# A change to a kernel

A Trainium2 kernel in raw Bass. Each change is traced through the code before it is run; then its result is given, and at the end why.

## The inputs

From the reference program:

~~~python
kernel_name = 'mk_vit_tower_cls_d1_tok_img256_r4_d1f86f'
~~~

The reference program's inputs, by name, type and shape:

~~~text
x: float32 [64, 64, 64, 1]
cls_tok: float32 [1, 1, 64]
L0_tok_p_w: float32 [3, 32]
L0_tok_p_b: float32 [32]
L0_tok_fw1: float32 [4, 32, 32, 12, 12, 2]
L0_tok_fw2: float32 [4, 32, 32, 12, 12, 2]
L0_tok_w_w: float32 [4, 32, 32]
L0_tok_w_b: float32 [4, 32]
L0_tok_bn_g: float32 [4, 32]
L0_tok_bn_b: float32 [4, 32]
L0_tok_q_w: float32 [32, 1]
L0_tok_q_b: float32 [1]
L0_attn_kln_weight: float32 [8, 1, 8]
L0_attn_kln_bias: float32 [8, 1, 8]
L0_attn_vln_weight: float32 [8, 1, 8]
L0_attn_vln_bias: float32 [8, 1, 8]
L0_ffn_router_w: float32 [8, 64]
L0_ffn_w1: float32 [8, 64, 64]
L0_ffn_b1: float32 [8, 64]
L0_ffn_w2: float32 [8, 64, 64]
L0_ffn_b2: float32 [8, 64]
~~~

## The kernel

This version passes the check below. Parts that the changes do not touch are left out, as marked.

~~~python
import numpy as np
import concourse.bass as bass
from concourse import mybir
from contextlib import ExitStack
BATCH, SIDE, CHANNELS, LAYERS = 64, 64, 32, 4
KX_HALF, KY = 12, 12
KX = 2 * KX_HALF
KYH = KY // 2
POSITIONS = SIDE * SIDE
SAMPLES = BATCH * POSITIONS
QUAD = 4
QUADS = BATCH // QUAD
FEATURE_ROWS = 3
FEATURED = 28
PASSES = LAYERS - 1
# ... lines 16 to 18 left out
DIM = HEADS * HEAD_DIM
# ... lines 20 to 31 left out
    for half in range(2):
# ... lines 33 to 37 left out
    for half in range(2):
# ... lines 39 to 65 left out
def shape_tables():
# ... lines 67 to 71 left out
    average = (p[:, None] % 32 == p[None, :] % 32).astype(np.float32) / QUAD
# ... lines 73 to 88 left out
def tower_kernel(nc, images, p_rows, p_cols, mode_w, conv_w, conv_t, layer_cols, q_cols, cls_tok, head_rows,
# ... lines 90 to 104 left out
    with ctx:
        def sem(name):
            return ctx.enter_context(nc.semaphore(name))
        def sems(name, n=2):
            return [sem(f"{name}{i}") for i in range(n)]
# ... lines 110 to 114 left out
        ps = ctx.enter_context(nc.psum_tensor("ps", [128, 8, 512], fp32))
        view = lambda at, n: arena[:, at:at + n]
        A_MODES = 0
        A_RING = A_MODES + BATCH * KY * KX_HALF
        A_OUT = A_RING + HELD * 768
        A_P = A_OUT + 2 * POSITIONS
        A_G = A_P + POSITIONS
# ... lines 122 to 125 left out
        half = lambda tile, h: tile[:, 2048 * h:2048 * h + 2048]
# ... lines 127 to 141 left out
        part = view(A_OUT + POSITIONS, 48 * CHANNELS).rearrange("p (k c) -> p k c", c=CHANNELS)
# ... lines 143 to 166 left out
        ident, average, image_of = masks[:, 0:128], masks[:, 128:256], masks[:, 256:288]
# ... lines 168 to 180 left out
        energy = take(3 * KY + 2)
        sums_oo, sums_ox = energy[:, 0:KY], energy[:, KY:3 * KY]
        lone_energy, other_energy = energy[:, 3 * KY:3 * KY + 1], energy[:, 3 * KY + 1:3 * KY + 2]
        energy_w, weighed = take(3 * KY + 2), take(3 * KY + 2)
# ... lines 185 to 188 left out
        cols2, pair_sums = take(2), take(2)
        (x2_sum, m_sum, w01, zero_sum, r1, r2, r3, mean, var, root, inv, t2, t4, qp, q4, qbias, eps_col,
# ... lines 191 to 194 left out
        expconv = take(FEATURED * CHANNELS)
        mode_q = take(32)
        hrows = take(256)
# ... lines 198 to 204 stand in the diff
        layer_in = sem("layer_in")
        tables_in, late_in, zeroed, grids_in = sem("tables_in"), sem("late_in"), sem("zeroed"), sem("grids_in")
# ... lines 207 to 210 left out
        spread_full_0, spread_ev_0 = sem("first_full"), sems("first_ev")
        first_st = sem("first_st")
        feats_zero, f_in = sem("feats_zero"), sems("f_in", FEATS)
        modes_st, last_st, late_st = sems("modes_st"), sem("last_st"), sem("late_st")
        w_in, signed = sems("w_in", KY), sem("signed")
        mix_full, mix_ev, mix_sq = sem("mix_full"), sem("mix_ev"), sem("mix_sq")
        x2_full, x2_ev = sem("x2_full"), sem("x2_ev")
        kx_turned, pads_zero = sem("kx_turned"), sem("pads_zero")
        ix_full, ix_ev, ix_st = sem("ix_full"), sems("ix_ev"), sems("ix_st", 4)
        late_half = sem("late_half")
        cols_ready, cols_full, var_ready, root_ready = (sem("cols_ready"), sem("cols_full"), sem("var_ready"),
                                                        sem("root_ready"))
        norm_ready = sem("norm_ready")
        ld = [sems("ld_a"), sems("ld_b")]
        g_in, g_first = sems("g_in", 3), sems("g_first")
        map_st = sems("map_st")
        turn_done = sem("turn_done")
        a_full, a_free = sems("a_full"), sems("a_free")
# ... lines 229 to 235 left out
        kl_in, xl_full, xl_ev, xl_st, gl_in = sem("kl_in"), sem("xl_full"), sem("xl_ev"), sem("xl_st"), sems("gl_in")
        stream_in, fin_full = sems("stream_in", 7), sem("fin_full")
        bank_full, bank_ev, line_st = sem("bank_full"), sem("bank_ev"), sems("line_st")
# ... lines 239 to 244 left out
        top[0] = A_P
# ... lines 246 to 253 left out
        assert top[0] <= A_P
        h1, n2 = kk, vk
        outt = view(A_P + 4 * COLS, 2048 + 128)
# ... lines 257 to 280 left out
        job_full = sems("job_full")
        job_ev = sems("job_ev")
# ... lines 283 to 289 left out
        stored = sem("stored")
# ... lines 291 to 296 left out
        tok_st = sems("tok_st", len(GROUPS))
# ... lines 298 to 302 left out
        def wait_full(eng, k):
            eng.wait_ge(job_full[k % 2], k // 2 + 1)
        def wait_evacuated(eng, k):
            eng.wait_ge(job_ev[k % 2], k // 2 + 1)
# ... lines 307 to 331 left out
        def sync_tokens(sp):
            o = as_slots(dev)
            for i in range(2):
                sp.wait_ge(out_ready, i + 1)
                for e in range(2):
                    sp.dma_start(out[32 * i + e:32 * i + 32:2, 1:TOKENS, :].rearrange("s t d -> t s d"),
                                 o[64 * e:64 * e + 64, 16 * i:16 * i + 16, :]).then_inc(stored, 16)
            sp.wait_ge(out_ready, 3)
            sp.dma_start(out[:, 0, :], o[0:BATCH, BATCH // 2, :]).then_inc(stored, 16)
            sp.wait_ge(stored, 80)
# ... lines 342 to 353 left out
        def scalar_tokens(act):
            def evac(k, dst, rows, width):
                wait_full(act, k)
                src = ps[0:rows, bank(k):bank(k) + 4, :].rearrange("p b n -> p (b n)")[:, 0:width]
# ... lines 358 to 376 left out
            def gelu(p):
                for i, (at, n) in enumerate(PARTS[0:2]):
                    k = J_UP + 2 * p + i
                    wait_full(act, k)
                    src = ps[:, bank(k):bank(k) + 4, :].rearrange("p b n -> p (b n)")[:, 0:n]
# ... lines 382 to 397 left out
        def tensor_tokens(pe):
# ... lines 399 to 402 left out
            def turn(k, tiles, source, rows):
# ... lines 404 to 601 left out
        def vector_chain(dve, links):
            def link(ins):
                links[0] += 1
                ins.then_inc(vchain, 1)
                dve.wait_ge(vchain, links[0])
# ... lines 607 to 614 left out
            def masked(k, at):
                wait_full(dve, k)
                src = ps[:, bank(k):bank(k) + 2, :].rearrange("p b (i d) -> p (b i) d", d=DIM)
# ... lines 618 to 645 left out
            def rest(i):
                k, (at, n) = (J_N2T, J_N2T2, J_N2C)[i], PARTS[i]
                dve.wait_ge(n2_high, i + 1)
                src = ps[64:128, bank(k):bank(k) + 4, :].rearrange("p b n -> p (b n)")[:, 0:n]
# ... lines 650 to 655 left out
            for whole, high, low in ((w1, w1h, w1l), (router, rth, rtl)):
                nc.vector.tensor_copy(high, whole).then_inc(parted, 1)
                dve.wait_ge(parted, 1 if whole is w1 else 3)
                nc.vector.tensor_tensor(low, whole, high.bitcast(fp32), ALU.subtract).then_inc(parted, 1)
# ... lines 660 to 725 left out
            for p in range(EXPERTS // 2):
                for j, (at, n) in enumerate(SPREAD):
# ... lines 728 to 730 left out
                    src = ps[:, b:b + 2, :].rearrange("p b n -> p (b n)")[:, 0:n]
# ... lines 732 to 781 left out
        def mode_of(l, u):
            return KY * l + u
        GROUPED = 4 * KYH
        def group_of(l, n):
            return GROUPED * l + n
        def first_half(l):
            return ORDER[l][0] // 8
        LAST_SIX = ((KYH - 1, 0), (KYH - 1, 1), (KYH - 2, 2), (KYH - 2, 3), (KYH - 1, 2), (KYH - 1, 3))
        def place_of(n):
            return divmod(n, 4) if n < GROUPED - 6 else LAST_SIX[n - (GROUPED - 6)]
        def turn_of(p, r):
            return GROUPED - 6 + LAST_SIX.index((p, r)) if (p, r) in LAST_SIX else 4 * p + r
# ... lines 794 to 797 left out
        def mix_order(l):
            groups = list(range(GROUPED)) if l < PASSES else []
            steps = []
            for u in range(KY):
                for turn in range(2):
# ... lines 803 to 829 stand in the diff
            return (256 * (2 * l + 2), (512 + 16 * POOLS) * l + 256)[batch % 2]
        def per_map(l):
            return 128 if l < PASSES - 1 else 32
        def stores(l, n):
            return sum(MOVED * per_map(i) for i in range(l)) + n * per_map(l)
# ... lines 835 to 854 stand in the diff
                                  both[64 * t:64 * t + 64, e, 8 * j:8 * j + 8]).then_inc(stored, 16)
        def first_tile(eng, l, p):
            for n in range(2):
                wait_group(eng, l, turn_of(p, n))
            q = ORDER[l][0]
            for t in range(2):
                for e in range(2):
# ... lines 862 to 867 stand in the diff
            shared = batch == LAST and a > 0
            n = 0
            for t in range(2):
                for j in range(2):
                    for r in range(2):
                        for m in range(2):
                            n += 1
                            if shared and n not in (range(3, 17, 3), range(1, 17, 3), range(2, 17, 3))[part]:
                                continue
                            q = min(ORDER[l][4 * batch + a:4 * batch + a + n_quads])
                            src = stage[batch % 2][64 * t + 32 * j:64 * t + 32 * j + 32, q % 4:q % 4 + n_quads]\
# ... lines 879 to 881 left out
                            eng.dma_start(dst, src).then_inc((modes_st[batch % 2], last_st, late_st)[part], 16)
        def last_tile(eng, t):
            for r in range(4):
                eng.dma_start(g_last[64 * t + r:64 * t + 4 * KY:4], line_d[:, t, r]).then_inc(gl_in[t], 16)
        def spectra_placed(eng, l):
            if l == 0:
                eng.wait_ge(modes_st[0], 256)
                eng.wait_ge(first_st, 256)
            else:
                for s in range(2):
                    eng.wait_ge(modes_st[s], (256 * (1 + 2 * l), (512 + 16 * POOLS) * l)[s])
                eng.wait_ge(last_st, 16 * SPS * l)
                eng.wait_ge(late_st, 16 * ACTS * l)
        block = ctx.enter_context(nc.Block())
        @block.sync
        def _(sp):
            for dst, src in ((img[0:BATCH, :], images), (fy.rearrange("p h n -> p (h n)"), fy_d), (fx, fx_d),
                             (masks, masks_d), (p0, p_rows[0:1, :].broadcast_to([128, 32]))):
                sp.dma_start(dst, src).then_inc(tables_in, 16)
            for j in range(QUAD):
# ... lines 902 to 907 left out
            for u in range(FEATS):
                n = min(FEATURED, BATCH - FEATURED * u)
                for r in range(4):
                    quarter = slice(1024 * r, 1024 * r + 1024)
# ... lines 912 to 917 left out
            for j in range(QUAD):
                for r in range(2):
                    for m in range(2):
                        at = 144 * (2 * r + m)
                        dst = modes_run[64 * m + 32 * r:64 * m + 32 * r + 32, 32:64]\
                            .rearrange("p (q j) t n -> p j q (t n)", j=QUAD)[:, j]
                        sp.dma_start(dst, first_stage[1][32 * j:32 * j + 32, :, at:at + 144]).then_inc(first_st, 16)
            def map_store(l, i, h):
                dst = maps_d[l, ORDER[l][i], :, 2048 * h:2048 * h + 2048]
                if l < PASSES - 1:
                    blocks = dst.rearrange("(g c) (j n) -> j c g n", g=4, j=QUAD)
                    for j in range(QUAD):
                        src = half(h_out(l, i), h)[32 * j:32 * j + 32].rearrange("c (g n) -> c g n", g=4)
                        sp.dma_start(blocks[j], src).then_inc(map_st[i % 2], 16)
                else:
                    sp.dma_start(dst, half(h_out(l, i), h)).then_inc(map_st[i % 2], 16)
            def input_load(l, i, h):
                sp.dma_start(half(h_in(l, i), h), maps_d[l - 1, ORDER[l][i], :, 2048 * h:2048 * h + 2048])\
                  .then_inc(ld[i % 2][h], 16)
            def g_load(l, i):
                q = ORDER[l][i]
                for t in range(2):
                    sp.dma_start(gtile[i % 3][64 * t:64 * t + 4 * KY],
                                 half_d[t, q].rearrange("y r g n -> (y r) g n"))\
                      .then_inc(g_in[i % 3], 16)
            def mix(l):
                for p in range(KYH - 2):
                    store_inverse(sp, l, p, 0)
# ... lines 946 to 965 stand in the diff
                            sp.wait_ge(a_free[pair], set_of(l, "out", i, h) + 1)
                        sp.wait_ge(clipped, quad_of(l, i) + 1)
# ... lines 968 to 972 left out
            for l in range(PASSES):
# ... lines 974 to 977 left out
            def stream_load(k):
                sp.dma_start(stream[slot(k)], maps_d[PASSES - 1, CONSUMED[k]]).then_inc(stream_in[slot(k)], 16)
            for s in range(2):
                sp.wait_ge(map_st[s], stores(PASSES, 0))
            for pair in range(2):
                sp.wait_ge(a_full[pair], PER_PASS * PASSES)
            stream_load(2)
            stream_load(3)
            sp.wait_ge(x2_ev, mode_of(LAYERS - 1, 6) + 1)
            stream_load(4)
            sp.wait_ge(x2_full, mode_of(LAYERS - 1, KY - 1) + 1)
# ... lines 989 to 1004 left out
        def _(pool):
# ... lines 1006 to 1015 left out
            for l in range(LAYERS):
                for j in range(QUAD):
                    pool.dma_start(wbd[l][32 * j:32 * j + 32, 32 * j:32 * j + 32], conv_w[l]).then_inc(layer_in, 16)
                if l == 0:
                    for dst, src in ((fyt.rearrange("p h n -> p (h n)"), fyt_d),
                                     (fx2.rearrange("p r n -> p (r n)"), fx2_d), (ix, ix_d), (iy, iy_d),
                                     (qcols, q_cols)):
                        pool.dma_start(dst, src).then_inc(layer_in, 16)
                pool.dma_start(lcols[l], layer_cols[l]).then_inc(layer_in, 16)
            for j in range(QUAD):
# ... lines 1026 to 1032 left out
            for j in range(QUAD):
                for r in range(2):
                    for m in range(2):
                        at = 144 * (2 * r + m)
                        dst = modes_run[64 * m + 32 * r:64 * m + 32 * r + 32, 0:32]\
                            .rearrange("p (q j) t n -> p j q (t n)", j=QUAD)[:, j]
# ... lines 1039 to 1042 left out
            def place(l, batch):
                parts = ((0, 2), (2, 2)) if batch == LAST else ((0, 4),)
                for a, n_quads in parts:
# ... lines 1046 to 1051 stand in the diff
                for ky in range(HELD, KY):
                    weights(l, ky)
                if l < PASSES:
                    pool.wait_ge(mix_full, mode_of(l, 0) + 1)
                    pool.wait_ge(signed, 2 * (KY * l + HELD))
# ... lines 1057 to 1059 left out
                    pool.wait_ge(pads_zero, 2 * l + 2)
                for ky in range(HELD, KY):
                    negate(l, ky)
# ... lines 1063 to 1068 stand in the diff
                    for ky in range(HELD):
                        weights(l + 1, ky)
                    for ky in range(HELD):
# ... lines 1072 to 1104 left out
        def _(act):
# ... lines 1106 to 1110 left out
            for h in range(2):
                act.wait_ge(part_full, h + 1)
                for ri in range(2):
                    src = ps[0:64, 2 * h:2 * h + 2, 0:384].rearrange("p b (c n) -> p n b c", c=4)
                    last = nc.scalar.copy(part[64 * ri:64 * ri + 64, :, 16 * h:16 * h + 16:2]
                                          .rearrange("p k (b c) -> p k b c", c=4), src[:, 48 * ri:48 * ri + 48])
                last.then_inc(part_a, 1)
            by_run = spect.rearrange("p (a t y k) -> p t y a k", a=4, t=2, y=KYH)
            def spect_part(copy, h):
                src = ps[:, 4 + h, 0:288].rearrange("p (y t a k) -> p t y a k", t=2, a=4, k=KX_HALF)
                for t in range(2):
                    last = copy(by_run[:, t, 3 * h:3 * h + 3], src[:, t])
                return last
            act.wait_ge(spect_full, 1)
            spect_part(nc.scalar.copy, 0).then_inc(spect_a, 1)
            def first_evac(copy, q):
                return copy(first_stage[q // 8][:, q % 8].rearrange("p (r n) -> p r n", r=2),
                            ps[:, 4 + 2 * (q % 2):6 + 2 * (q % 2), 0:288])
            for q in range(0, QUADS, 2):
                act.wait_ge(spread_full_0, q + 1)
                first_evac(nc.scalar.copy, q).then_inc(spread_ev_0[0], 1)
            def mixed_target(l, u):
                if l < PASSES:
# ... lines 1134 to 1136 left out
            def mix(l):
                for what, n, part in mix_order(l):
                    if what == "half" and part:
                        i = mode_of(l, n)
                        act.wait_ge(mix_full, i + 1)
                        if n >= 4 and l < PASSES:
                            act.wait_ge(x2_ev, i - 3)
                            act.wait_ge(kx_turned, 2 * (KYH * l + n // 2 - 1))
# ... lines 1145 to 1157 stand in the diff
            def relu(l, q, h):
                if q >= 2:
                    act.wait_ge(map_st[q % 2], stores(l, q // 2))
                    act.wait_ge(h_turned, 2 * quad_of(l, q - 2) + 2)
                for pair in range(2 if h else 1):
                    act.wait_ge(a_full[pair], set_of(l, "out", q, h) + 1)
                    nc.scalar.activation(half(h_out(l, q), h)[:, 1024 * pair:1024 * pair + 1024],
                                         ps[:, 2 * pair:2 * pair + 2, :].rearrange("p b n -> p (b n)"), ACT.Relu,
                                         bias=shift[l], scale=scale[l]).then_inc(a_free[pair], 1)
            def square(l, q, h):
                for pair in range(2 if h else 1):
                    act.wait_ge(a_full[pair], set_of(l, "next", q, h) + 1)
                    src = ps[:, 2 * pair:2 * pair + 2, :]
                    i = 4 * q + 2 * h + pair
                    nc.scalar.activation(src, src, ACT.Square, accum_out=sums_x2[:, i:i + 1])\
                        .then_inc(a_free[pair], 1)
            def modes_evac(l, q, b):
# ... lines 1175 to 1178 left out
                nc.scalar.copy(stage[batch % 2][:, ORDER[l][q] % 4].rearrange("p (a y k) -> p y a k", a=8, y=KYH)
                               [:, 3 * b:3 * b + 3],
                               ps[:, 4 + b, 0:288].rearrange("p (y a k) -> p y a k", y=3, a=8)).then_inc(xs_ev, 1)
            for l in range(PASSES):
                mix(l)
                act.wait_ge(norm_ready, l + 1)
                for q in range(QUADS + 1):
                    if q < QUADS:
                        relu(l, q, 0)
                    if q:
                        square(l, q - 1, 0)
                    if q < QUADS:
                        relu(l, q, 1)
                    if q:
                        modes_evac(l, q - 1, 0)
# ... lines 1194 to 1199 stand in the diff
            nc.scalar.copy(packed[:, 0:2048], ps[:, 4:8, :].rearrange("p b n -> p (b n)")).then_inc(pm_ev, 1)
            act.wait_ge(pm_full, 2)
            nc.scalar.copy(packed[0:64, 2048:2560], ps[0:64, 4, :]).then_inc(pm_ev, 1)
            act.wait_ge(xl_full, 1)
            act.wait_ge(pm_st, 16 * 6)
            nc.scalar.copy(x_last.rearrange("p (b n) -> p b n", b=2), ps[:, 5:7, 0:384]).then_inc(xl_ev, 1)
# ... lines 1206 to 1208 left out
            for g in range(4):
                act.wait_ge(bank_full, g + 1)
                for rows in (slice(0, 32), slice(64, 96)):
# ... lines 1212 to 1222 left out
        def _(pe):
# ... lines 1224 to 1234 left out
            for ky in range(KY):
                last = nc.tensor.matmul(ps[:, 4 + ky // 6, 48 * (ky % 6):48 * (ky % 6) + 48],
                                        part[:, 4 * ky:4 * ky + 4, :].rearrange("p j c -> p (j c)"), fx,
# ... lines 1238 to 1261 left out
            def mode_products(l, u, turn):
                i, s, p, h = mode_of(l, u), u % 2, u // 2, u % 2
                pe.wait_ge(signed, 2 * mode_of(l, 2 * p + 1) + 2)
                if u >= 2:
                    pe.wait_ge(mix_sq, i - 1)
                for k in range(3 * turn, 3 * turn + 3):
                    for e in range(2):
                        for m in range(2):
                            rows = slice(64 * m, 64 * m + 64)
                            last = nc.tensor.matmul(ps[64 * e:64 * e + 64, 2 * s + m, 0:384]
                                                    .rearrange("p (b k) -> p k b", b=BATCH)[:, k],
                                                    ring[2 * p + e][rows, 6 * h + k, :],
# ... lines 1274 to 1289 stand in the diff
                    pe.wait_ge(kx_turned, 2 * (KYH * l + p) + r // 2 + 1)
                if n == 0:
# ... lines 1292 to 1301 stand in the diff
                    rows = slice(64 * e, 64 * e + 64)
                    last = nc.tensor.matmul(ps[:, b + e, :], ix[rows, :], kxin(l, p)[rows, 512 * c:512 * c + 512],
                                            start=True, stop=True)
# ... lines 1305 to 1311 stand in the diff
                    pe.wait_ge(gam_read, 1)
                else:
# ... lines 1314 to 1316 left out
                for what, n, part in mix_order(l):
                    if what == "half":
                        mode_products(l, n, part)
                    elif what == "inverse":
                        inverse(l, n)
                    elif what == "sums":
                        sums(l)
            def free_pair(l, kind, q, h, pair):
# ... lines 1325 to 1333 stand in the diff
                        rows = slice(32 * r, 32 * r + 32)
                        at = 2048 * h + 512 * x
# ... lines 1336 to 1338 left out
            def out_set(l, q, h):
# ... lines 1340 to 1345 left out
                elif l:
# ... lines 1347 to 1351 left out
                else:
                    u, at = QUAD * q // FEATURED, 128 * (q % (FEATURED // QUAD))
                    pe.wait_ge(conv_exp, 1)
                    pe.wait_ge(f_in[u], 16 * 8)
                    for pair in range(2):
                        free_pair(l, "out", q, h, pair)
                        for g in (2 * pair, 2 * pair + 1):
                            rows = slice(32 * g, 32 * g + 32)
                            nc.tensor.matmul(ps[:, g, :], expconv[rows, at:at + 128],
                                             feats[u][rows, 512 * h:512 * h + 512], start=True, stop=False)
                if h == 0 and q == 0:
                    for parity in range(2):
                        pe.wait_ge(g_first[parity], first_written(l, KYH))
                elif h == 0:
                    pe.wait_ge(g_in[s], tile_use(l, q))
                for i, turn in enumerate(TURNS):
                    if i >= 2:
                        pe.wait_ge(turn_done, 2 * (2 * quad_of(l, q) + h) + i - 1)
                    for n in range(2):
                        for half_x, b in turn:
                            rows = slice(64 * half_x, 64 * half_x + 48)
# ... lines 1373 to 1380 left out
            def y_transform(l, q, yh):
# ... lines 1382 to 1389 left out
                for x in range(4):
                    for r in range(4):
                        rows = slice(32 * r, 32 * r + 32)
                        here = turned[rows, 2048 * yh:2048 * yh + 2048]
                        src = here.rearrange("p (h g n) -> p g h n", h=2, g=4)[:, x]
# ... lines 1395 to 1441 left out
            def last_inverse(c):
                for i, turn in enumerate(TURNS):
                    if i >= 2:
                        pe.wait_ge(turn_done, 4 * QUADS * PASSES + 2 * c + i - 1)
# ... lines 1446 to 1485 left out
        def _(dve):
            links = [0]
            def link(ins):
                links[0] += 1
                ins.then_inc(vchain, 1)
                dve.wait_ge(vchain, links[0])
            tt, ts, stt = nc.vector.tensor_tensor, nc.vector.tensor_scalar, nc.vector.scalar_tensor_tensor
# ... lines 1493 to 1517 left out
            for h in range(2):
                dve.wait_ge(part_full, h + 1)
                for ri in range(2):
                    src = ps[64:128, 2 * h:2 * h + 2, 0:384].rearrange("p b (c n) -> p n b c", c=4)
# ... lines 1522 to 1528 left out
            src = ps[:, 5, 0:288].rearrange("p (y t a k) -> p t y a k", t=2, a=4, k=KX_HALF)
# ... lines 1530 to 1569 left out
            def of_mode(l, u):
                if l < PASSES:
                    return mixed(l, u // 2).rearrange("p (b x) -> p b x", b=BATCH)[:, :, 0:KX]\
                        .rearrange("p b (m h k) -> p h m b k", m=2, h=2)[:, u % 2]
                return last_modes[:, u // 2].rearrange("p (m h k b) -> p h m b k", m=2, h=2, b=BATCH)[:, u % 2]
# ... lines 1575 to 1577 left out
            def pairs_of(l, u, o):
                own, held = scratch(l)
                link(ttr(out=held[0:64, 0], in0=o[0:64, 0], in1=o[0:64, 1], scale=1.0, scalar=0.0, op0=ALU.mult,
                         op1=ALU.add, accum_out=pair_sums[0:64, u:u + 1]))
            def mode_sums(l, u):
                i = mode_of(l, u)
                o = of_mode(l, u)
                b = skip_bank(l, u)
                dve.wait_ge(mix_ev, i + 1)
                dve.wait_ge(x2_full, i + 1)
# ... lines 1588 to 1600 left out
            def first_sums(l):
# ... lines 1602 to 1606 left out
                link(tt(cols2[:, 1:2], m_sum, real, ALU.mult))
                link(ts(t2, m_sum, 1.0 / BATCH, None, ALU.mult))
                link(ts(junk_row, first_row, t2, None, ALU.subtract))
                link(ttr(out=first_row, in0=junk_row, in1=junk_row, scale=1.0, scalar=0.0, op0=ALU.mult, op1=ALU.add,
                         accum_out=zero_sum))
            def squares_of_first(l):
                own, held = scratch(l)
                pairs_of(l, 0, own)
                link(ttr(out=held, in0=own, in1=own, scale=1.0, scalar=0.0, op0=ALU.mult, op1=ALU.add,
                         accum_out=sums_oo[:, 0:1]))
            def turn_kx(l, p):
                if p == 0:
                    dve.wait_ge(pads_zero, 2 * l + 2)
# ... lines 1620 to 1625 stand in the diff
                src = mixed(l, p).rearrange("p (b x) -> p b x", b=BATCH)[:, 32 * j:32 * j + 32]
                dst = kxin(l, p)[:, 1024 * j:1024 * j + 1024].rearrange("p (b o) -> p b o", o=32)
                nc.vector.transpose(dst, src).then_inc(kx_turned, 1)
            def early_sums(l):
                dve.wait_ge(mix_sq, mode_of(l, 1) + 1)
# ... lines 1631 to 1648 left out
            def norm_sums(l):
                dve.wait_ge(mix_sq, mode_of(l, KY - 1) + 1)
                dve.wait_ge(x2_ev, mode_of(l, KY - 1) + 1)
                ttr(out=weighed, in0=energy, in1=energy_w, scale=1.0, scalar=0.0, op0=ALU.mult, op1=ALU.add,
# ... lines 1653 to 1660 stand in the diff
            def norm(l):
                dve.wait_ge(root_ready, l + 1)
                link(nc.vector.reciprocal(inv, root))
                link(tt(scale[l], inv, lcols[l][:, 1:2], ALU.mult))
                link(stt(out=shift[l], in0=scale[l], scalar=t2, in1=lcols[l][:, 2:3], op0=ALU.mult, op1=ALU.add))
# ... lines 1666 to 1680 stand in the diff
                            turn_kx(l, n // 2)
                        if n == 2:
                            first_sums(l)
                        if n == 4:
# ... lines 1685 to 1694 stand in the diff
                        norm(l)
            def relu(l, q):
                if q >= 2:
                    dve.wait_ge(map_st[q % 2], stores(l, q // 2))
                dst = half(h_out(l, q), 0)[:, 1024:2048]
                dve.wait_ge(a_full[1], set_of(l, "out", q, 0) + 1)
                ts(dst, ps[:, 2:4, :].rearrange("p b n -> p (b n)"), scale[l], shift[l], ALU.mult, ALU.add)\
                    .then_inc(a_free[1], 1)
                dve.wait_ge(a_free[1], set_of(l, "out", q, 0) + 1)
                ts(dst, dst, 0.0, None, ALU.max).then_inc(clipped, 1)
            def square(l, q):
# ... lines 1706 to 1709 left out
            def turn_map(l, q, h):
                n = quad_of(l, q)
                for pair in range(2):
                    dve.wait_ge(a_free[pair], set_of(l, "out", q, h) + 1)
                dve.wait_ge(clipped, n + 1)
# ... lines 1715 to 1722 stand in the diff
            def turn_spectra(l, q):
                n = quad_of(l, q)
                dve.wait_ge(y_full, n + 1)
# ... lines 1726 to 1733 stand in the diff
                    nc.vector.transpose(dst, src).then_inc(y_turned, 1)
            for l in range(PASSES):
                mix(l)
                for q in range(QUADS + 1):
                    if q < QUADS:
                        relu(l, q)
                    if q:
                        square(l, q - 1)
# ... lines 1742 to 1747 left out
            ts(q4, qcols[:, 0:1], 1.0 / QUAD, None, ALU.mult).then_inc(q_ready, 1)
            link(ts(mode_q[:, 4:32], image_of[:, 4:32], qp, None, ALU.mult))
            ts(mode_q[:, 0:4].rearrange("p (r e) -> p e r", r=2), image_of[:, 0:4].rearrange("p (e r) -> p e r", e=2), qp,
# ... lines 1751 to 1756 left out
            ts(placed[:, 60:64], image_of[:, 0:4], f1, None, ALU.mult).then_inc(z_ready, 1)
# ... lines 1758 to 1762 left out
def laid_out(x, cls_tok, L0_tok_p_w, L0_tok_p_b, L0_tok_fw1, L0_tok_fw2, L0_tok_w_w, L0_tok_w_b, L0_tok_bn_g,
# ... lines 1764 to 1770 left out
    mode_w = np.stack([f, f[:, :, :, :, :, ::-1]], axis=3).reshape(LAYERS, KY, 128, KX_HALF * 64)
    cols = np.stack([a(L0_tok_w_b), a(L0_tok_bn_g), a(L0_tok_bn_b)], axis=2)
    layer_cols = np.tile(cols, (1, QUAD, 1))
    q_cols = np.stack([np.tile(a(L0_tok_q_w)[:, 0], QUAD), np.tile(a(L0_tok_q_b), 128)], axis=1)
# ... lines 1775 to 1800 left out
~~~

## The check

Each version is built for the chip and then run in the instruction-level simulator with its race detector on. The run must end, and the outputs must be finite and agree with the reference within bounds. A version can fail by a data race, a semaphore race, a deadlock, NaN or inf, wrong values, a read of memory that it has not written, or a refusal by the build. The simulator fills memory that was never written with NaN and refuses most reads of bytes that still belong to an earlier tile.

## Change 1, to the kernel above

~~~diff
--- before.py
+++ after.py
@@ -198,7 +198,7 @@
         stats = take(12 * QUADS)
         gtile = [t.rearrange("p (x n) -> p x n", x=16) for t in (take(2048), *xhalf[0:2])]
         x_pair = [view(at, 4096).rearrange("p (e n) -> p e n", e=2)
-                  for at in (A_G, A_P, A_G, A_P, A_G + 2048, A_P)]
+                  for at in (A_G, A_P, A_G, A_P, A_G + 2048, A_MODES)]
         SCRATCH = top[0]
         top[0] += 4 * SLOTS + 3 * SLOTS * HEADS
         assert top[0] <= ARENA, top[0]
@@ -803,27 +803,32 @@
                     steps.append(("half", u, turn))
                     if 2 * u + turn >= AHEAD and groups:
                         steps.append(("inverse", groups.pop(0), 0))
+                    if turn and u < KY - 1:
+                        steps += [("square", u, 0), ("cross", u, 0)]
             tail = [("inverse", n, 0) for n in groups]
-            return steps + tail[0:1] + [("sums", 0, 0)] + tail[1:2] + [("root", 0, 0)] + tail[2:3] + [("norm", 0, 0)] + tail[3:]
+            last = [("cross", KY - 1, 0), *tail[0:2], ("square", KY - 1, 0), *tail[2:3], ("sums", 0, 0), *tail[3:4],
+                    ("root", 0, 0), *tail[4:5], ("norm", 0, 0), *tail[5:6]]
+            return steps + last
         LAST_GROUPS = GROUPED - AHEAD
-        LAST_BANKS = (6, 4, 2, 6, 4, 6)
-        LAST_BEFORE = (17, None, None, 18, 19, 21)
-        LAST_BY = (0, 0, 1, 0, 1, 0)
+        LAST_BANKS = (0, 6, 4, 0, 6, 4)
+        LAST_BEFORE = (None, 17, None, 18, 19, 20)
+        LAST_BY = (0, 0, 1, 0, 0, 1)
         def inverse_bank(n):
             return 6 if n < LAST_GROUPS else LAST_BANKS[n - LAST_GROUPS]
-        def evac_by(n):
-            return LAST_BY[n - LAST_GROUPS] if n >= LAST_GROUPS else 0 if n % 2 else 1
-        def evac_of(l, n):
-            who = evac_by(n)
-            whole = sum(evac_by(i) == who for i in range(GROUPED))
-            return who, whole * l + sum(evac_by(i) == who for i in range(n + 1))
+        def shared(n):
+            return n < LAST_GROUPS - 1 and n % 2 == 1
+        def copied_by(n, who):
+            return shared(n) or who == (LAST_BY[n - LAST_GROUPS] if n >= LAST_GROUPS else 0)
+        def copies(l, n, who):
+            return sum(copied_by(i, who) for i in range(GROUPED)) * l + sum(copied_by(i, who) for i in range(n + 1))
         def wait_group(eng, l, n):
-            who, count = evac_of(l, n)
-            eng.wait_ge(ix_ev[who], count)
+            for who in range(2):
+                if copied_by(n, who):
+                    eng.wait_ge(ix_ev[who], copies(l, n, who))
         def skip_bank(l, u):
             return 6 if u == 1 or (l == PASSES and u % 2) else 4
         def half_stored(l, p, i):
-            return 64 * ((KYH // 2 - (p % 2 and i)) * l + p // 2)
+            return 64 * ((KYH // 2 - i) * l + p // 2)
         def first_written(l, p):
             return 64 * (KYH // 2 * l + p // 2)
         def staged(l, batch):
@@ -835,20 +840,21 @@
         def loads(l, n):
             return 16 * (MOVED * (l - 1) + n)
         TURNS = (((0, 0), (1, 1)), ((0, 2), (1, 3)), ((0, 1), (1, 0)), ((0, 3), (1, 2)))
-        def inverse_evac(copy, l, n):
+        def inverse_evac(copy, l, n, banks):
             b, c, p = inverse_bank(n), chunk(l, n), place_of(n)[0]
-            return copy(x_pair[p][:, :, 512 * c:512 * c + 512], ps[:, b:b + 2, :])
+            return copy(x_pair[p][:, banks, 512 * c:512 * c + 512], ps[:, b + banks.start:b + banks.stop, :])
         def staging_free(eng, l, n):
             p, r = place_of(n)
-            eng.wait_ge(ix_st[2 * (p % 2) + r // 2], half_stored(l, p, r // 2))
-            if p >= 2:
+            if p < KYH - 1:
+                eng.wait_ge(ix_st[2 * (p % 2) + r // 2], half_stored(l, p, r // 2))
+            if 2 <= p < KYH - 1:
                 eng.wait_ge(g_first[p % 2], first_written(l, p))
         def store_inverse(eng, l, p, i):
             for n in range(2):
                 wait_group(eng, l, turn_of(p, 2 * i + n))
             j = (i + first_half(l)) % 2
             both = x_pair[p].rearrange("p e (q n) -> p e q n", n=128)
-            stored = late_half if (p, i) == (KYH - 1, 1) else ix_st[2 * (p % 2) + i]
+            stored = late_half if p >= KYH - 2 and i else ix_st[2 * (p % 2) + i]
             for e in range(2):
                 for t in range(2):
                     eng.dma_start(half_d[t, 8 * j:8 * j + 8, 2 * p + e].rearrange("q r g n -> (r g) q n"),
@@ -862,6 +868,10 @@
                     row = 64 * t + 4 * (2 * p + e)
                     eng.dma_start(gtile[0][row:row + 4].rearrange("r g n -> r (g n)").rearrange("r (g n) -> r g n", g=16),
                                   x_pair[p][64 * t:64 * t + 64, e, 128 * q:128 * q + 128]).then_inc(g_first[p % 2], 16)
+        def last_pair_gone(eng, l):
+            eng.wait_ge(ix_st[2], half_stored(l, KYH + 1, 0))
+            eng.wait_ge(late_half, 128 * (l + 1))
+            eng.wait_ge(g_first[1], first_written(l, KYH + 1))
         LAST = QUADS // 4 - 1
         SPS, ACTS, POOLS = 6, 5, 5
         def place_part(eng, l, batch, a, n_quads, part):
@@ -946,20 +956,20 @@
                     store_inverse(sp, l, p, 1)
                 store_inverse(sp, l, KYH - 2, 0)
                 store_inverse(sp, l, KYH - 1, 0)
-                store_inverse(sp, l, KYH - 2, 1)
+                sp.wait_ge(ix_st[1], half_stored(l, KYH - 2, 1))
+                sp.wait_ge(g_first[0], first_written(l, KYH - 2))
                 sp.wait_ge(ix_st[0], half_stored(l, KYH, 0))
                 sp.wait_ge(ix_st[2], half_stored(l, KYH + 1, 0))
-                sp.wait_ge(ix_st[1], half_stored(l, KYH - 2, 1))
-                sp.wait_ge(g_first[0], first_written(l, KYH - 2))
                 g_load(l, 1)
-                sp.wait_ge(ix_st[1], half_stored(l, KYH, 1))
+                sp.wait_ge(late_half, 128 * l + 64)
                 sp.wait_ge(g_first[0], first_written(l, KYH))
                 g_load(l, 2)
             def layer_pass(l):
                 for s in range(2):
                     sp.wait_ge(map_st[s], stores(l, 0))
                 sp.wait_ge(ix_st[2], half_stored(l, KYH + 1, 0))
-                sp.wait_ge(late_half, 64 * (l + 1))
+                sp.wait_ge(ix_st[3], half_stored(l, KYH - 1, 1))
+                sp.wait_ge(late_half, 128 * (l + 1))
                 for i in range(QUADS - KEPT):
                     for h in range(2):
                         for pair in range(2):
@@ -1046,6 +1056,7 @@
                     pool.wait_ge(xs_ev, 2 * quad_of(l, 4 * batch + a + n_quads - 1) + 2)
                     if batch == 0:
                         pool.wait_ge(x2_full, mode_of(l, KY - 1) + 1)
+                        last_pair_gone(pool, l)
                     place_part(pool, l, batch, a, n_quads, 0)
             for l in range(LAYERS):
                 spectra_placed(pool, l)
@@ -1063,6 +1074,8 @@
                 if l < PASSES:
                     for p in range(KYH):
                         first_tile(pool, l, p)
+                    pool.wait_ge(ix_st[2], half_stored(l, KYH + 1, 0))
+                    store_inverse(pool, l, KYH - 2, 1)
                     store_inverse(pool, l, KYH - 1, 1)
                 if l + 1 < LAYERS:
                     pool.wait_ge(xs_ev, 2 * quad_of(l, 0) + 2)
@@ -1145,13 +1158,16 @@
                         src = ps[:, 2 * (n % 2):2 * (n % 2) + 2, 0:384]
                         nc.scalar.copy(mixed_target(l, n), src.rearrange("p m (b k) -> p m b k", b=BATCH))\
                             .then_inc(mix_ev, 1)
+                    elif what == "square":
+                        i = mode_of(l, n)
+                        src = ps[:, 2 * (n % 2):2 * (n % 2) + 2, 0:384]
                         act.wait_ge(mix_ev, i + 1)
                         nc.scalar.activation(src, src, ACT.Square, accum_out=sums_oo[:, n:n + 1] if n else unused)\
                             .then_inc(mix_sq, 1)
-                    elif what == "inverse" and evac_of(l, n)[0] == 0:
+                    elif what == "inverse" and copied_by(n, 0):
                         act.wait_ge(ix_full, group_of(l, n) + 1)
                         staging_free(act, l, n)
-                        inverse_evac(nc.scalar.copy, l, n).then_inc(ix_ev[0], 1)
+                        inverse_evac(nc.scalar.copy, l, n, slice(0, 1 if shared(n) else 2)).then_inc(ix_ev[0], 1)
                     elif what == "root":
                         act.wait_ge(var_ready, l + 1)
                         nc.scalar.activation(root, var, ACT.Sqrt, bias=eps_col).then_inc(root_ready, 1)
@@ -1194,6 +1210,7 @@
                         square(l, q - 1, 1)
                         modes_evac(l, q - 1, 1)
                 act.wait_ge(xs_ev, 2 * QUADS * (l + 1))
+                last_pair_gone(act, l)
                 place_part(act, l, LAST, 2, 2, 2)
             mix(LAYERS - 1)
             act.wait_ge(pm_full, 1)
@@ -1274,16 +1291,17 @@
                                                     modes[rows, :, e, p, 6 * h + k], start=True, stop=True)
                 if turn:
                     last.then_inc(mix_full, 1)
-                elif i:
+                    skip_products(l, u)
+            def skip_products(l, u):
+                i, p, h = mode_of(l, u), u // 2, u % 2
+                if i:
                     pe.wait_ge(x2_ev, i - 1 if u in (1, 2) or l == PASSES else i)
-                for m in range(2):
-                    e = (turn + m) % 2
+                for m, e in ((0, 0), (1, 1), (0, 1), (1, 0)):
                     rows = slice(64 * m, 64 * m + 64)
                     last = nc.tensor.matmul(ps[64 * e:64 * e + 64, skip_bank(l, u) + m, 0:384],
                                             wbd[l][rows, 64 * m:64 * m + 64], modes[rows, :, e, p, 6 * h:6 * h + 6],
                                             start=True, stop=True)
-                if turn:
-                    last.then_inc(x2_full, 1)
+                last.then_inc(x2_full, 1)
             def inverse(l, n):
                 (p, r), b, c = place_of(n), inverse_bank(n), chunk(l, n)
                 if n % 2 == 0:
@@ -1292,10 +1310,10 @@
                     pe.wait_ge(x2_ev, mode_of(l, 1) + 1)
                 elif n < LAST_GROUPS:
                     wait_group(pe, l, n - 1)
-                elif n == LAST_GROUPS + 1:
+                elif n == LAST_GROUPS:
+                    pe.wait_ge(mix_sq, mode_of(l, KY - 2) + 1)
+                elif n == LAST_GROUPS + 2:
                     pe.wait_ge(x2_ev, mode_of(l, KY - 1) + 1)
-                elif n == LAST_GROUPS + 2:
-                    pe.wait_ge(mix_sq, mode_of(l, KY - 1) + 1)
                 else:
                     wait_group(pe, l, LAST_BEFORE[n - LAST_GROUPS])
                 for e in range(2):
@@ -1305,7 +1323,7 @@
                 last.then_inc(ix_full, 1)
             def sums(l):
                 pe.wait_ge(cols_ready, l + 1)
-                nc.tensor.matmul(ps[:, 0, 0:2], average, cols2, start=True, stop=True).then_inc(cols_full, 1)
+                nc.tensor.matmul(ps[:, 2, 0:2], average, cols2, start=True, stop=True).then_inc(cols_full, 1)
             def mix(l):
                 spectra_placed(pe, l)
                 if l == 0:
@@ -1325,9 +1343,9 @@
                 if SETS[kind, q, h]:
                     pe.wait_ge(a_free[pair], set_of(l, kind, q, h))
                 elif pair == 0:
+                    wait_group(pe, l, LAST_GROUPS + 3)
+                else:
                     pe.wait_ge(var_ready, l + 1)
-                else:
-                    wait_group(pe, l, LAST_GROUPS + 2)
             def blocks32(w, source, h, pair, last_one):
                 for x in range(4):
                     for r in (2 * pair, 2 * pair + 1):
@@ -1620,6 +1638,8 @@
                 if p >= 2:
                     dve.wait_ge(ix_full, group_of(l, 4 * (p - 1)))
                 turn_half(l, p, 0)
+                if p == 0:
+                    pairs_of(l, 1, of_mode(l, 1))
                 turn_half(l, p, 1)
             def turn_half(l, p, i):
                 j = (i + first_half(l)) % 2
@@ -1653,8 +1673,8 @@
                     accum_out=cols2[:, 0:1]).then_inc(cols_ready, 1)
             def spread_of(l):
                 dve.wait_ge(cols_full, l + 1)
-                link(ts(mean, ps[:, 0, 1:2], float(QUAD) / SAMPLES, None, ALU.mult))
-                link(ts(t2, ps[:, 0, 0:1], float(QUAD) / SAMPLES, None, ALU.mult))
+                link(ts(mean, ps[:, 2, 1:2], float(QUAD) / SAMPLES, None, ALU.mult))
+                link(ts(t2, ps[:, 2, 0:1], float(QUAD) / SAMPLES, None, ALU.mult))
                 ts(var, t2, 0.0, None, ALU.max).then_inc(var_ready, 1)
                 link(tt(t4, mean, lcols[l][:, 0:1], ALU.add))
                 link(tt(t2, lcols[l][:, 0:1], t4, ALU.subtract))
@@ -1666,15 +1686,15 @@
                 dve.sem_inc(norm_ready, 1)
             def mix(l):
                 for what, n, part in mix_order(l):
-                    if what == "half" and part:
+                    if what == "cross":
+                        if n == KY - 1 and l < PASSES:
+                            dve.wait_ge(ix_full, group_of(l, 4 * (KYH - 2)))
+                            dve.wait_ge(mix_ev, mode_of(l, n) + 1)
+                            turn_half(l, KYH - 1, 0)
                         mode_sums(l, n)
-                        if n == 1:
+                        if n == 1 and l == PASSES:
                             pairs_of(l, 1, of_mode(l, 1))
                         if n == KY - 1:
-                            if l < PASSES:
-                                dve.wait_ge(ix_full, group_of(l, 4 * (KYH - 2)))
-                                turn_half(l, KYH - 1, 0)
-                            norm_sums(l)
                             if l < PASSES:
                                 turn_half(l, KYH - 1, 1)
                         elif n % 2 and l < PASSES:
@@ -1685,10 +1705,12 @@
                             squares_of_first(l)
                         if n == 6:
                             early_sums(l)
-                    elif what == "inverse" and evac_of(l, n)[0] == 1:
+                    elif what == "inverse" and copied_by(n, 1):
                         dve.wait_ge(ix_full, group_of(l, n) + 1)
                         staging_free(dve, l, n)
-                        inverse_evac(nc.vector.tensor_copy, l, n).then_inc(ix_ev[1], 1)
+                        inverse_evac(nc.vector.tensor_copy, l, n, slice(1 if shared(n) else 0, 2)).then_inc(ix_ev[1], 1)
+                    elif what == "sums":
+                        norm_sums(l)
                     elif what == "root":
                         spread_of(l)
                     elif what == "norm":
@@ -1715,8 +1737,9 @@
                 if n:
                     dve.wait_ge(y_full, n)
                 if q == 0 and h == 0:
-                    dve.wait_ge(ix_st[2], half_stored(l, KYH + 1, 0))
-                    dve.wait_ge(late_half, 64 * (l + 1))
+                    for i in range(2):
+                        dve.wait_ge(ix_st[2 + i], half_stored(l, KYH - 1, i))
+                    dve.wait_ge(g_first[1], first_written(l, KYH - 1))
                 src = half(h_out(l, q), h).rearrange("p (b u y) -> p b u y", u=2, y=32)
                 dst = turned.rearrange("p (u h b c) -> p h b u c", u=2, h=2, c=32)[:, h]
                 nc.vector.transpose(dst, src).then_inc(h_turned, 1)
@@ -1726,8 +1749,8 @@
                 if n:
                     dve.wait_ge(xs_full, 2 * n)
                 if q == 0:
-                    for i in range(2):
-                        dve.wait_ge(ix_st[i], half_stored(l, KYH, i))
+                    dve.wait_ge(ix_st[0], half_stored(l, KYH, 0))
+                    dve.wait_ge(late_half, 128 * l + 64)
                 for e in range(2):
                     src = ps[:, 4 + e:8:2, :].rearrange("p s (x c) -> p c x s", c=32)
                     dst = spectra.rearrange("p (k e c) -> p e c k", e=2, c=32)[:, e]
~~~

### Trace

1. Hunks in order.
- `x_pair[5]` moves from `A_P` to `A_MODES`.
- `mix_order` gains "square" and "cross" steps and a new tail.
- `LAST_BANKS`, `LAST_BEFORE` and `LAST_BY` change. Odd groups below 17 are split between Scalar and Vector, and `ix_ev` is counted by `copies`.
- `half_stored` counts change.
- `inverse_evac` takes banks. `staging_free` no longer waits for p = 5.
- `store_inverse` puts (4,1) and (5,1) on `late_half`. `last_pair_gone` is new.
- Sync `mix` and `layer_pass` waits change. Pool takes store (4,1).
- Scalar square becomes its own step. Skip products move after turn 1.
- The inverse waits change, and `sums` moves to bank 2. `free_pair` changes.
- `pairs_of(l, 1)` moves into `turn_kx`. Vector `mix` is reordered.
- The waits in `turn_map` and `turn_spectra` change.

2. Group order. `LAST_BANKS` has six entries, so AHEAD is 6 and `LAST_GROUPS` is 18. Group n is issued at 2u+turn = n+6. Groups 16 and 17 are (4,0) and (4,1). Groups 18..23 are (5,0), (5,1), (4,2), (4,3), (5,2), (5,3). The new tail is cross 11, 18, 19, square 11, 20, sums, 21, root, 22, norm, 23.

3. PSUM banks in the tail.
- Group 18 takes banks 0,1. Mode 10 was there, and the Tensor engine waits `mix_sq >= mode_of(l, 10) + 1`.
- Group 19 takes 6,7 after group 17.
- Group 20 takes 4,5 after `x2_ev` of mode 11.
- Groups 21, 22 and 23 follow 18, 19 and 20 on the same banks.
- `sums` writes bank 2 after `cols_ready`, which Vector sends after `mix_sq` of mode 11.
- The next pass's pair 0 waits for group 21. Pair 1 waits for `var_ready`, which follows both linked reads of bank 2.

The banks are ordered.

4. Split copies. Could Scalar on bank 6 and Vector on bank 7 collide? They are separate banks. The next group calls `wait_group(pe, l, n - 1)`, which now waits for both copiers when the group is shared. `copies` counts 8 Vector groups from sharing plus groups 20 and 23, matching the increments.

5. Skip products. The order (0,0), (1,1), (0,1), (1,0) writes row tile m only into `skip_bank + m`, so no two row tiles share a bank. For u = 3 (l < PASSES) the wait is `x2_ev >= i`, mode 2 evacuated. For u = 2 it is i-1, so mode 0 has left bank 4, while mode 1 used bank 6. This holds.

6. Is there a cycle through the new tail? `turn_half(5,0)` waits for `ix_full >= 24l+16`, produced by group 15, and `mix_ev` of mode 11, which Scalar sends before its copy of group 17. Group 18 waits for `kx_turned >= 12l+11`, given by that transpose. Group 20 needs mode 11's `x2_ev`, which is in `mode_sums(11)`, earlier on Vector. Its staging waits are `ix_st[1] >= 64(2l+2)` and `g_first[0] >= 64(3l+2)`, both from p = 0 and 2. No cycle appears.

7. `x_pair[5]` at `A_MODES`: does group 18's copy overwrite modes being read? The copy waits for `ix_full` of group 18, which is after the last product and skip product of mode 11 in Tensor order, and the Trainium skill (TensorE: Matmul & The Clock Gate) says matmuls complete in program order. Refilling by Pool and Scalar is held by `last_pair_gone`: `ix_st[2] >= 64(3l+3)`, `late_half >= 128(l+1)`, `g_first[1] >= 64(3l+3)`; Sync waits for the first two totals in `layer_pass`. Three even-half stores of 64 per layer match the first, and (4,1)+(5,1) match the second. The bytes are protected.

8. Totals of `half_stored`. With i = 0 three stores per layer go to `ix_st[0]` and to `ix_st[2]`. With i = 1 two go to `ix_st[1]` (p = 0, 2) and two to `ix_st[3]` (p = 1, 3). Multiplier 3-i is right.

9. Which waits left with the staging change? Formerly, before group (5,r) was copied, `staging_free` waited for p = 3's store on `ix_st[2 + r//2]` and its `g_first[1]`. That also kept p = 5's DMA from being issued while p = 3's was in flight. Now `if p < KYH - 1` skips both. Sync issues `store_inverse(3, 0)`, later `store_inverse(5, 0)`, both on `ix_st[2]`, with only `wait_group` for 18 and 19 before the second. Nothing in those groups' chain waits for p = 3's store to finish.

10. Is an intermediate value of that semaphore read? `turn_map` at q = 0, h = 0 waits `ix_st[2] >= half_stored(l, KYH - 1, 0)`. For l = 0 this is 128. Stores p = 1, 3, 5 add 64 each. p = 1 is finished (staging for p = 3), giving 64. The next 64 can come from p = 3, or partly from p = 5's four DMAs. The old wait was for the total, 192. The Trainium skill (DMA: Bandwidth & Descriptors) says completion is not FIFO per issuing engine, and that two DMAs in flight on one semaphore let the later's increments fill the earlier's count. If met that way, Vector writes `turned` over a staging pair that p = 3's store may still be reading.

11. Does `g_first[1]` have the same flaw? Vector waits for 64(3l+2), while pool's p = 5 first tile may be in flight with p = 3's. But `turn_map` first waits for `a_free` of the first out set, and the Tensor engine held that set for `g_first[parity] >= first_written(l, KYH)`, the full 64(3l+3). This one is closed. The same chain says nothing of `ix_st[2]`: pool issues the first tiles before its own wait on `ix_st[2]`, and `g_load(l, 1)` is not needed for q = 0.

12. `late_half`. Pool runs `store_inverse(pool, l, 4, 1)` then `store_inverse(pool, l, 5, 1)`. The second waits only for groups 22 and 23, on banks freed by 19 and 20, and not for the first store. Sync runs `sp.wait_ge(late_half, 128 * l + 64)` before `g_load(l, 2)`, and `turn_spectra` waits for the same value. At l = 0, 64 can be made of, say, 48 from (4,1) and 16 from (5,1). Each DMA is also 16 separate increments. So the wait can be met while a (4,1) store still reads `x_pair[4]`. This repeats step 10 in a plainer form, on the first layer.

13. Could queue order save it? Both stores are on one pool queue, but the cited page denies completion order even within one queue. The printed code places no other wait between them.

14. `pairs_of(l, 1)` between the two half turns reads pair 0's mixed modes. Scalar overwrites them only after `kx_turned >= 2(6l+1)`, which needs the second half. `link` waits before that. Ordered.

15. Weighing. Banks, evacuation counts, the `A_MODES` reuse and the dependency graph hold. The fault is intermediate thresholds on semaphores shared by two unordered in-flight DMA sets: `ix_st[2]` at 128 and `late_half` at 64 in layer 0. Wrong bytes would depend on timing, while the ambiguous waits exist on every schedule, so a semaphore race is the expected first report. The remaining doubt is whether the detector takes one queue's DMAs as ordered; if it does, the version would probably pass.

Verdict before the run: it fails with a semaphore race (chance of passing: 30 in 100).

### Result

The version failed with a semaphore race.

~~~text
SemaphoreRace: DVE (I-14446) waits for semaphore $157 ix_st2 >= 128, which can be met by SP (I-153) (incremented it to 80), SP (I-154) (incremented it to 96), SP (I-155) (incremented it to 112), SP (I-156) (incremented it to 128) and also by SP (I-172) (incremented it to 144), SP (I-173) (incremented it to 160), SP (I-174) (incremented it to 176), SP (I-175) (incremented it to 192): on hardware the wait may pass after either.
~~~

## Trying a fix

Step 10 found it: DVE's `ix_st2 >= 128` counts p = 3's stores (SP I-153 to I-156), yet p = 5's (I-172 to I-175) are unordered. Sync must wait between them. Step 12's `late_half` needs the same on Pool; step 11's partial `g_first[1]` count becomes the total.

~~~diff
--- before.py
+++ after.py
@@ -956,4 +956,5 @@
                     store_inverse(sp, l, p, 1)
                 store_inverse(sp, l, KYH - 2, 0)
+                sp.wait_ge(ix_st[2], half_stored(l, KYH - 1, 0))
                 store_inverse(sp, l, KYH - 1, 0)
                 sp.wait_ge(ix_st[1], half_stored(l, KYH - 2, 1))
@@ -1077,4 +1078,5 @@
                     pool.wait_ge(ix_st[2], half_stored(l, KYH + 1, 0))
                     store_inverse(pool, l, KYH - 2, 1)
+                    pool.wait_ge(late_half, 128 * l + 64)
                     store_inverse(pool, l, KYH - 1, 1)
                 if l + 1 < LAYERS:
@@ -1740,5 +1742,5 @@
                     for i in range(2):
                         dve.wait_ge(ix_st[2 + i], half_stored(l, KYH - 1, i))
-                    dve.wait_ge(g_first[1], first_written(l, KYH - 1))
+                    dve.wait_ge(g_first[1], first_written(l, KYH))
                 src = half(h_out(l, q), h).rearrange("p (b u y) -> p b u y", u=2, y=32)
                 dst = turned.rearrange("p (u h b c) -> p h b u c", u=2, h=2, c=32)[:, h]
~~~

Both new waits count stores already issued on their own queue, so they add no cycle, and the later stores' increments then follow the counted ones. The `g_first[1]` wait asks for 64(3l+3), which the Tensor engine already required before the first out set. Pair 5 stays at `A_MODES`, and `turn_map` still need not wait for its stores. The doubt is a hidden hazard in the moved staging or in left-out lines; passing is more likely than not. Chance of passing: 69 in 100.

The patched version passed the check.

The run confirms that the patched version passes, though it was not run on a chip. The patch cures the fault, and pair 5 stays at `A_MODES`. It gives up the overlap of pair 5's first-half stores with pair 3's on Sync, and of stores (4,1) and (5,1) on Pool. The `late_half` wait and the raised `g_first[1]` count were not tested alone; the Tensor engine already waited for that total.

## Why change 1 failed

Unless the waiting engine already knows the count reached, a DMA increment that a wait does not count is safe only after that wait or after the increments it counted; the Trainium skill's DMA page says that issue order is not completion order. Before the change, `staging_free` for pair 5 and the full total in `turn_map` protected the wait on `ix_st[2]`; with both gone, pair 5's increments could fill pair 3's count. On a chip Vector could pass early and write `turned`, likely over staging still being read (its placement is left out).

The trace in hindsight. Steps 9 and 10 decided it, and both hold. Step 12's second fault, `late_half` at 64 with (4,1) and (5,1) both in flight, is not in the message; the patched version orders the two stores on Pool. Step 11's closing through `a_free` holds for the data. Step 15's doubt is settled: the checker does not take one queue's DMAs as completing in order. That `turned` overlaps pair 3's staging rested on left-out lines.

To carry over. When a buffer move drops the wait between two DMA groups that increment one semaphore, recheck every wait on a partial count of it: either the waiting engine already knows the count reached, or the threshold is a total that no later in-flight group can help to reach, or the later group is issued only after that wait or after another wait for the earlier group.
